# A change to a kernel

A Trainium2 kernel in raw Bass. Each change is traced through the code before it is run; then its result is given, and at the end why.

## The inputs

From the reference program:

~~~python
kernel_name = 'mk_xattn_ffn_d2_seqx_r8_9a0997'
~~~

The reference program's inputs, by name, type and shape:

~~~text
x: float32 [8, 256, 128]
ctx_1024: float32 [8, 256, 128]
L0_xattn_wq: float32 [128, 128]
L0_xattn_bq: float32 [128]
L0_xattn_wk: float32 [128, 128]
L0_xattn_bk: float32 [128]
L0_xattn_wv: float32 [128, 128]
L0_xattn_bv: float32 [128]
L0_xattn_wo: float32 [128, 128]
L0_xattn_bo: float32 [128]
L0_ffn_w1: float32 [512, 128]
L0_ffn_conv_w: float32 [512, 1, 3]
L0_ffn_conv_b: float32 [512]
L0_ffn_w2: float32 [128, 512]
L1_xattn_Wq: float32 [128, 1024]
L1_xattn_bq: float32 [1024]
L1_xattn_Wk: float32 [128, 1024]
L1_xattn_bk: float32 [1024]
L1_xattn_Wv: float32 [128, 1024]
L1_xattn_bv: float32 [1024]
L1_xattn_Wo: float32 [1024, 128]
L1_xattn_bo: float32 [128]
L1_ffn_gate_kernel: float32 [128, 16]
L1_ffn_gate_bias: float32 [16]
L1_ffn_w_gate: float32 [16, 128, 64]
L1_ffn_w_up: float32 [16, 128, 64]
L1_ffn_w_down: float32 [16, 64, 128]
L1_ffn_sw_gate: float32 [128, 128]
L1_ffn_sw_up: float32 [128, 128]
L1_ffn_sw_down: float32 [128, 128]
~~~

## The kernel

This version passes the check below. Parts that the changes do not touch are left out, as marked.

~~~python
from contextlib import ExitStack
import numpy as np
import concourse.bass as bass
from concourse import mybir
F32 = mybir.dt.float32
BF16 = mybir.dt.bfloat16
ALU = mybir.AluOpType
ACT = mybir.ActivationFunctionType
AX = mybir.AxisListType
P = 128
B, S = 8, 256
T = S // P
H0, D0 = 16, 8
WIN = 64
NB = S // WIN
KEYS = 2 * WIN
QT = 32
KT = WIN + QT
# ... lines 19 to 25 stand in the diff
E, M1 = 16, 64
EC = E * M1 // P
MC = EC + 1
RING = 3
# ... lines 30 to 34 left out
MASKED = -1e30
GONE = -1e30
PICKED = -2e30
SCALE0 = float(D0) ** -0.5
# ... lines 39 to 45 stand in the diff
         "q1_max": 1, "q1_clip": 1, "q1_rec": 1, "q1_s": 1, "q1_inv": 1, "q1_big": 2, "q1_int": 1, "q1T_ps": 1, "q1b_ps": 1,
         "q1T_sb": 1, "q1b_sb": 1, "h_ps": 2, "h_sb": 2, "c_mid": HC, "c_left": HC, "c_all": HC, "th": 2, "silu": 2,
# ... lines 48 to 53 left out
for _p in ("l1", "l2", "l3", "l4"):
    COUNT.update({_p + "_st": T, _p + "_mv": T, _p + "_ve": 1, _p + "_rs": 1, _p + "_xn": T})
def layers_kernel(nc, a, out):
    ctx = ExitStack()
    with ctx:
        def sb(name, shape, dt=F32):
            return ctx.enter_context(nc.sbuf_tensor(name, shape, dt))
# ... lines 61 to 67 stand in the diff
        s_setp = ctx.enter_context(nc.semaphore("s_setp"))
        s_seta = ctx.enter_context(nc.semaphore("s_seta"))
        s_gate2 = ctx.enter_context(nc.semaphore("s_gate2"))
        s_bias = ctx.enter_context(nc.semaphore("s_bias"))
        s_rows = ctx.enter_context(nc.semaphore("s_rows"))
        def have(eng, name, b, k=None):
            n = COUNT[name]
            if isinstance(b, int):
                if b >= 0:
                    eng.wait_ge(sem[name], b * n + (n if k is None else k + 1))
            else:
                eng.wait_ge(sem[name], b * n + (n if k is None else k + 1))
        w0 = sb("w0_s", [P, 4, P])
        wq, wk, wv, wo = (w0[:, i, :] for i in range(4))
        columns = sb("columns_s", [P, 3 + 4 * HC + 3 * C1])
        bq, bk, bv = (columns[:, i:i + 1] for i in range(3))
        cw = columns[:, 3:3 + 3 * HC].rearrange("p (c k) -> p c k", k=3)
        cb = columns[:, 3 + 3 * HC:3 + 4 * HC]
# ... lines 86 to 107 stand in the diff
        repg, repe = sb("repg", [P, T, 8]), sb("repe", [P, T, 8])
# ... lines 109 to 115 stand in the diff
        lve = {p: sb(p + "_ve_s", [P, T]) for p in xn}
        lrs = {p: sb(p + "_rs_s", [P, T]) for p in xn}
        xnT = sb("xnT", [P, S])
# ... lines 119 to 126 stand in the diff
        PT = sb("PT", [P, 2, H0, WIN])
        rden = sb("rden_s", [P, S])
        oT = sb("oT", [P, S])
        x1, x1k = sb("x1_s", [P, T, P]), sb("x1k_s", [P, T, P])
        am1, cl1, rc1, s1, iv1 = (sb(n, [P, T]) for n in ("am1", "cl1", "rc1", "s1", "iv1"))
        big1 = sb("big1", [P, T, P])
# ... lines 133 to 141 stand in the diff
        x2 = sb("x2_s", [P, T, P])
        x2res = sb("x2res_s", [P, T, P])
        ctxn = sb("ctxn", [P, T, P])
        G = sb("G", [P, P])
        PG = sb("PG", [P, H1, P])
# ... lines 147 to 160 left out
        cparts = sb("cparts", [P, T, PARTS, 32], BF16)
        cT = sb("cT", [96, S], BF16)
# ... lines 163 to 169 stand in the diff
        F = [ps(f"F{i}", [P, 512]) for i in range(2)]
        MB = [ps(f"M{i}", [P, 512]) for i in range(3)]
        R = [MB[0], MB[1], F[0]]
        CB = [MB[2][:, :], O[:, :, :].rearrange("p a s -> p (a s)")]
        Y = F[1]
# ... lines 175 to 180 stand in the diff
        MOE_LOADS = [(gk, "gk"), (mg, "mg"), (mu, "mu"), (md, "md")]
        N_L0 = 16 * 3
        N_FFN = 16 * len(FFN_LOADS)
# ... lines 184 to 192 stand in the diff
        def wait_made(eng, sem_, steps, name):
            eng.wait_ge(sem_, len(steps) - steps[::-1].index(name))
        SV_WQ = 3 + C1
# ... lines 196 to 201 left out
        def _(sp):
            def load_x(b):
                have(sp, "xres", b - 1)
                have(sp, "l1_xn", b - 1)
                sp.dma_start(x_s[:, :, :], a["x"][b].rearrange("(t p) d -> p t d", p=P)).then_inc(sem["x_in"], 16)
            def load_ctxT(b):
                have(sp, "v_ps", b - 1)
                sp.dma_start(ctxT[:, WIN:], a["ctxT"][b]).then_inc(sem["ctxT_in"], 16)
# ... lines 210 to 232 stand in the diff
            load_x(0)
            load(sp, "l0", [(w0, "w0"), (columns, "columns")])
# ... lines 235 to 278 stand in the diff
        def _(pool):
            done = [0]
            def step(ins):
                assert done[0] < len(CONSTS)
                done[0] += 1
                ins.then_inc(s_const, 1)
                pool.wait_ge(s_const, done[0])
            def make_idents():
                for m_, name in ((ident, "ident"), (identb, "identb")):
                    wait_made(pool, s_fill, FILLS, name)
# ... lines 289 to 312 stand in the diff
                    m_ = pick[32 * k:32 * k + 32, :, :, :]
                    step(pool.affine_select(out=m_, in_=m_, compare_op=ALU.is_equal, fill=0.0, base=0,
                                            pattern=[[-2, EC], [-1, 2], [0, M1]], channel_multiplier=1))
                assert done[0] == len(CONSTS), done[0]
            def norm(p, b):
                have(pool, p + "_mv", b)
                pool.tensor_tensor(lve[p][:, :], lmv[p][:, :, 1], eps[:, :], ALU.add).then_inc(sem[p + "_ve"], 1)
                have(pool, p + "_ve", b)
                have(pool, p + "_xn", b - 1)
                pool.tensor_tensor(lrs[p][:, :], lve[p][:, :], mhalf[:, :], ALU.pow).then_inc(sem[p + "_rs"], 1)
# ... lines 323 to 327 left out
            def split_rem(b):
                have(pool, "qk_sb", b)
                pool.tensor_tensor(rem[:, :, :], qk[:, :, :], parts[:, 0, :, :], ALU.subtract).then_inc(sem["split_r"], 1)
            def split_low(b):
                have(pool, "split_mid", b)
                pool.tensor_tensor(parts[:, 2, :, :], rem[:, :, :], parts[:, 1, :, :], ALU.subtract)\
                    .then_inc(sem["parts"], 1)
# ... lines 335 to 345 left out
            def iteration(t, stage1=True, stage2=True, nxt=True, nxt2=True):
                if nxt:
                    split_rem(t + 1)
                    split_low(t + 1)
                if stage2:
                    norm("l3", t - 1)
                    residual2(t - 1)
                    norm("l4", t - 1)
                if stage1:
                    norm("l2", t)
                if nxt:
                    residual(t + 1)
                if stage2:
                    weigh(t - 1)
                if nxt2:
                    norm("l1", t + 2)
# ... lines 362 to 371 left out
            pool.wait_ge(loaded["sums"], N_SUMS)
# ... lines 373 to 379 left out
        def _(act):
            def front(b):
                have(act, "xnT_ps", b)
                have(act, "qk_ps", b - 1)
                nc.scalar.activation(xnT[:, :], proj_bank(b)[:, 0:S], ACT.Copy).then_inc(sem["xnT_sb"], 1)
            def proj(b):
# ... lines 386 to 404 stand in the diff
                    have(act, "st_ps", b, k)
                    have(act, "pv_ps", b, n - 2) if n >= 2 else have(act, "pv_ps", b - 1, n + 2)
                    nc.scalar.activation(PT[:, n % 2, 8 * (k % 2):8 * (k % 2) + 8, :].rearrange("p h q -> p (h q)"),
                                         A[k % 2][:, :], ACT.Exp).then_inc(sem["probs"], 1)
# ... lines 409 to 418 left out
            def ffn_mid(b):
                for c in range(HC):
# ... lines 421 to 423 left out
                    nc.scalar.activation(hc[:, c, :], hs[:, c, 1:S + 1], ACT.Identity, bias=cb[:, c:c + 1],
                                         scale=cw[:, c, 1:2]).then_inc(sem["c_mid"], 1)
            def ffn_tanh(b, half):
# ... lines 427 to 429 left out
                nc.scalar.activation(th[:, 2 * half:2 * half + 2, :], hc[:, 2 * half:2 * half + 2, :], ACT.Tanh, scale=0.5)\
                    .then_inc(sem["th"], 1)
# ... lines 432 to 444 left out
            def attend(b):
                have(act, "x3T_ps", b)
                have(act, "a_ps", b - 1)
                nc.scalar.activation(x3T[:, :], MB[1][:, 0:S], ACT.Copy, bias=1.0).then_inc(sem["x3T_sb"], 1)
# ... lines 449 to 452 left out
            def logits(b):
                have(act, "lg_ps", b)
                have(act, "gate", b - 1)
                nc.scalar.activation(lth[:, :, :].rearrange("p t e -> p (t e)"), MB[1][:, 0:T * E], ACT.Tanh,
                                     scale=0.5).then_inc(sem["lg_th"], 1)
            def experts(b, c):
                have(act, "gu_ps", b, c)
                have(act, "m_a", b, c - RING) if c >= RING else have(act, "m_a", b - 1)
                nc.scalar.activation(gth[:, c % RING, :], R[c % RING][:, 0:S], ACT.Tanh, scale=0.5)\
                    .then_inc(sem["g_th"], 1)
# ... lines 463 to 467 left out
            def moe(b):
# ... lines 469 to 481 left out
            act.wait_ge(loaded["l0"], N_L0)
            nc.scalar.activation(bqs[:, :], bq, ACT.Copy, scale=SCALE0).then_inc(s_seta, 1)
            act.wait_ge(s_seta, 1)
            def setup():
                for k in range(8):
                    r, odd = k // 2, k % 2
                    act.wait_ge(s_setp, (1, 2, 4, 5)[r])
                    dst = (AT if r < 2 else BV)[:, 8 * (r % 2) + odd:8 * (r % 2) + 8:2, :]
                    nc.scalar.activation(dst, (MB if r % 2 == 0 else F)[odd][:, :].rearrange("p (h j) -> p h j", j=P), ACT.Copy, scale=SCALE1 if k < 4 else 1.0)\
                        .then_inc(s_seta, 1)
            def iteration(t, stage1=True, stage2=True, nxt=True):
                if stage2:
                    ffn_in(t - 1)
                if nxt:
                    front(t + 1)
                if stage2:
                    ffn_mid(t - 1)
                if stage1:
                    exps(t, 0, 2)
                if stage2:
                    ffn_tanh(t - 1, 0)
                if stage1:
                    exps(t, 2, 4)
                if stage2:
                    ffn_tanh(t - 1, 1)
                if nxt:
                    proj(t + 1)
                if stage1:
                    exps(t, 4, 6)
                if nxt:
                    split_mid(t + 1)
                if stage1:
# ... lines 514 to 522 stand in the diff
                    attend(t - 1)
                if stage1:
                    gram_values(t, 0)
                    gram_values(t, 1)
                    gram_values(t, 2)
                if stage2:
                    tokens4(t - 1)
                if stage1:
                    gram_values(t, 3)
                if stage2:
                    logits(t - 1)
                    experts(t - 1, 0)
                    experts(t - 1, 1)
                if stage2:
                    moe(t - 1)
            front(0)
            proj(0)
# ... lines 540 to 550 stand in the diff
            iteration(B - 1, nxt=False)
            iteration(B, stage1=False, nxt=False)
        @block.tensor
        def _(pe):
# ... lines 555 to 560 left out
            def values_proj(b):
                have(pe, "ctxT_in", b)
                have(pe, "probs", b - 1)
                for n in range(NB):
                    last = pe.matmul(A[0][:, P * n:P * n + P], ctxT[:, WIN * n:WIN * n + KEYS], wv,
                                     start=True, stop=True)
                last.then_inc(sem["v_ps"], 1)
            def qk_proj(b):
                have(pe, "xnT_sb", b)
# ... lines 570 to 576 stand in the diff
                    t, hg = k // 4, k % 4
                    bank = A[(k + 1) % 2]
                    if k == 0:
                        have(pe, "qk_sb", b)
                        have(pe, "probs", b - 1)
                    elif k == 1:
# ... lines 583 to 602 stand in the diff
                if k == 1:
                    have(pe, "max_lo", b)
# ... lines 605 to 616 stand in the diff
                if n == 0:
# ... lines 618 to 622 left out
                for what in range(first, last):
                    for h in range(HG):
                        for g in range(H0 // HG):
                            w = V[:, n, g, h, :] if what == 0 else denom[:, h, :]
                            c = 2 * WIN * what + WIN * (n % 2)
                            tile = pe.matmul(OV[n // 2][32 * g:32 * g + 32, c:c + WIN], w,
                                             PT[:, n % 2, HG * g + h, :], start=(h == 0), stop=(h == HG - 1),
                                             skip_group_check=True)
# ... lines 631 to 730 left out
            def gate_up(b, c):
# ... lines 732 to 737 left out
                bank = R[c % RING]
# ... lines 739 to 758 left out
            def down(b, c):
# ... lines 760 to 763 left out
                for t in range(T):
                    last = pe.matmul(Y[:, P * t:P * t + P], inter[:, c, P * t:P * t + P], md[:, c, :],
# ... lines 766 to 775 stand in the diff
                gate_up(b, 3)
                scores(2)
                gate_up(b, 4)
                scores(3)
                turn_weights(b)
                gate_up(b, 5)
                combine(b, 0)
                combine(b, 1)
                scores(4)
                gate_up(b, 6)
                down(b, 0)
                combine(b, 2)
                scores(5)
                down(b, 1)
                gate_up(b, 7)
                down(b, 2)
                combine(b, 3)
                down(b, 3)
                scores(6)
                gate_up(b, 8)
                down(b, 4)
                scores(7)
                down(b, 5)
                down(b, 6)
                if rows is not None:
                    max_rows(rows)
                down(b, 7)
                down(b, 8)
            def setup_bo():
                pe.matmul(O[:, 0, 0:P], bv.broadcast_to([P, P]), wo, start=True, stop=True).then_inc(s_bias, 1)
            def setup_products(first, last):
                pe.wait_ge(loaded["keys"], 16) if first == 0 else pe.wait_ge(loaded["l1"], N_L1)
# ... lines 808 to 820 left out
            def setup_scales():
                pe.wait_ge(s_setv, SV_ABS)
                wait_made(pe, s_fill, FILLS, "denom_own")
                pe.matmul(MB[2][:, 0:2], ones[:, :], wabs[:, :], start=True, stop=True).then_inc(s_setp, 1)
# ... lines 825 to 832 left out
            def setup_sum_rows():
                pe.wait_ge(s_setv, SV_ROWS)
                for k in range(8):
                    src = AT if k < 4 else BV
                    bank = MB[k % 2]
                    if k >= 2:
                        pe.wait_ge(s_setv, SV_ROWS + k - 1)
# ... lines 840 to 846 stand in the diff
                    ffn_up(t - 1)
                    mix(t - 1, 2, 5)
                if nxt:
# ... lines 850 to 852 left out
                if stage2:
# ... lines 854 to 877 stand in the diff
                    values(t, 2)
# ... lines 879 to 881 left out
                if stage1:
# ... lines 883 to 900 left out
                if stage1:
                    gram_values(t, 3)
                if stage2:
                    logits(t - 1)
# ... lines 905 to 915 stand in the diff
            pe.wait_ge(loaded["l0"], N_L0)
            values_proj(0)
# ... lines 918 to 936 stand in the diff
            setv = [0]
            def step(ins):
                setv[0] += 1
                ins.then_inc(s_setv, 1)
# ... lines 941 to 948 left out
            def norm_apply(p, src, b):
                have(dve, p + "_rs", b)
                for t in range(T):
                    v.tensor_scalar(xn[p][:, t, :], src[:, t, :], lmv[p][:, t, 0:1], lrs[p][:, t:t + 1],
                                    ALU.subtract, ALU.mult).then_inc(sem[p + "_xn"], 1)
# ... lines 954 to 959 left out
            def values_in(b):
# ... lines 961 to 963 left out
                dst = V[:, :, :, :, :].rearrange("p n g h c -> p (n g) (h c)")
                for h in range(HG):
                    ins = v.tensor_copy(dst[:, :, (HG * D0 + D0) * h:(HG * D0 + D0) * h + D0], src[:, :, h, :])
                ins.then_inc(sem["v_sb"], 1)
            def row_max(b, k):
                t, hg = k // 4, k % 4
                have(dve, "s_ps", b, k)
                if k == 0:
                    have(dve, "maxT_ps", b - 1)
                v.tensor_reduce(mx[:, HG * hg:HG * hg + HG, t], A[(k + 1) % 2][:, 0:HG * KT]
                                .rearrange("p (h c) -> p h c", c=KT), AX.X, ALU.max).then_inc(sem["rowmax"], 1)
            def max_parts(b):
                have(dve, "maxT_ps", b)
                have(dve, "max_rows", b - 1)
                v.tensor_scalar(nhl[:, 0, :], A[1][0:H0 * T, 0:P], -1.0, None, ALU.mult).then_inc(sem["max_hi"], 1)
                have(dve, "max_hi", b)
                v.scalar_tensor_tensor(out=nhl[:, 1, :], in0=A[1][0:H0 * T, 0:P], scalar=-1.0, in1=nhl[:, 0, :],
                                       op0=ALU.mult, op1=ALU.subtract).then_inc(sem["max_lo"], 1)
            def attn_out(b, half):
                have(dve, "pv_ps", b, 2 * half + 1)
                cols = slice(2 * WIN * half, 2 * WIN * half + 2 * WIN)
                v.reciprocal(rden[:, cols], OV[half][:, 2 * WIN:4 * WIN]).then_inc(sem["rden"], 1)
                have(dve, "rden", b, half)
                if half == 0:
                    have(dve, "op_ps", b - 1)
                v.tensor_tensor(oT[:, cols], OV[half][:, 0:2 * WIN], rden[:, cols], ALU.mult).then_inc(sem["o_div"], 1)
# ... lines 990 to 1002 left out
            def ffn_quant(b):
# ... lines 1004 to 1011 left out
                v.tensor_scalar(s1[:, :], rc1[:, :], 127.0, None, ALU.mult).then_inc(sem["q1_s"], 1)
# ... lines 1013 to 1020 left out
            def ffn_take(b):
                have(dve, "q1b_sb", b)
                have(dve, "c_all", b - 1)
                for f in range(2):
                    have(dve, "h_ps", b, f)
                    v.tensor_tensor(hs[:, 2 * f:2 * f + 2, 1:S + 1], F[f][:, :].rearrange("p (c s) -> p c s", c=2),
                                    q1b[:, None, :].broadcast_to([P, 2, S]), ALU.mult).then_inc(sem["h_sb"], 1)
            def ffn_conv(b, half):
                for c in (2 * half, 2 * half + 1):
                    have(dve, "c_mid", b, c)
                    v.scalar_tensor_tensor(out=hc[:, c, :], in0=hs[:, c, 0:S], scalar=cw[:, c, 0:1], in1=hc[:, c, :],
                                           op0=ALU.mult, op1=ALU.add).then_inc(sem["c_left"], 1)
                for c in (2 * half, 2 * half + 1):
                    have(dve, "c_left", b, c)
                    v.scalar_tensor_tensor(out=hc[:, c, :], in0=hs[:, c, 2:S + 2], scalar=cw[:, c, 2:3],
                                           in1=hc[:, c, :], op0=ALU.mult, op1=ALU.add).then_inc(sem["c_all"], 1)
            def ffn_silu(b, half):
                cs = slice(2 * half, 2 * half + 2)
                have(dve, "th", b, half)
                v.scalar_tensor_tensor(out=hc[:, cs, :], in0=th[:, cs, :], scalar=1.0, in1=hc[:, cs, :], op0=ALU.add,
                                       op1=ALU.mult).then_inc(sem["silu"], 1)
            def ffn_quant2(b):
# ... lines 1043 to 1054 left out
                v.tensor_scalar(s2[:, :], rc2[:, :], 127.0, None, ALU.mult).then_inc(sem["q2_s"], 1)
# ... lines 1056 to 1067 left out
            def add2(b):
# ... lines 1069 to 1072 left out
                for t in range(T):
                    v.scalar_tensor_tensor(out=x2[:, t, :], in0=F[1][:, P * t:P * t + P], scalar=iv2[:, t:t + 1],
                                           in1=x1k[:, t, :], op0=ALU.mult, op1=ALU.add).then_inc(sem["x2"], 1)
# ... lines 1076 to 1090 left out
            def route(b, rows, quant):
# ... lines 1092 to 1096 left out
                def link(ins, wait=True):
# ... lines 1098 to 1101 left out
                    if wait and n[0] < COUNT["gate"]:
# ... lines 1103 to 1124 left out
                for t in range(T):
                    ins = v.tensor_tensor(emask[:, t, 0:E].rearrange("p (g e) -> p g e", g=GROUPS),
# ... lines 1127 to 1147 left out
                v.tensor_tensor(cr1[:, :, :], comb[:, :, :], cparts[:, :, 0, 0:E], ALU.subtract).then_inc(s_gate2, 1)
                dve.wait_ge(s_gate2, 3 * b + 1)
                v.tensor_copy(cparts[:, :, 1, 0:E], cr1[:, :, :]).then_inc(s_gate2, 1)
                dve.wait_ge(s_gate2, 3 * b + 2)
                v.tensor_tensor(cr2[:, :, :], cr1[:, :, :], cparts[:, :, 1, 0:E], ALU.subtract).then_inc(s_gate2, 1)
# ... lines 1153 to 1155 left out
            def gate(b, c):
# ... lines 1157 to 1159 left out
                v.scalar_tensor_tensor(out=ga[:, c % RING, :], in0=gth[:, c % RING, :], scalar=1.0,
                                       in1=R[c % RING][:, 0:S], op0=ALU.add, op1=ALU.mult).then_inc(sem["m_a"], 1)
            def gate_by_up(b, c):
# ... lines 1163 to 1166 left out
                else:
                    v.scalar_tensor_tensor(out=inter[:, c, :], in0=ga[:, c % RING, :], scalar=0.5,
                                           in1=R[c % RING][:, S:2 * S], op0=ALU.mult, op1=ALU.mult).then_inc(sem["m_b"], 1)
# ... lines 1170 to 1174 left out
            made = []
            def put(name, ap, value):
                made.append(name)
                v.memset(ap, value).then_inc(s_fill, 1)
            def fill_first():
                put("mhalf", mhalf[:, :], -0.5)
                put("eps", eps[:, :], LN_EPS)
                put("pad", ctxT[:, 0:WIN], 0.0)
# ... lines 1183 to 1193 stand in the diff
                put("pick", pick[:, :, :, :], 1.0)
                put("cparts", cparts[:, :, :, :], 0.0)
                wait_made(dve, s_fill, FILLS, "cparts")
                for h in range(HG):
                    put("denom_own", denom[:, h, D0 * h:D0 * h + D0], 1.0)
# ... lines 1199 to 1202 left out
            def setup_queries():
                dve.wait_ge(loaded["queries"], 16)
# ... lines 1205 to 1213 left out
            def setup_magnitudes():
                dve.wait_ge(loaded["ffn"], N_FFN)
# ... lines 1216 to 1225 left out
            def setup_weights():
                for i, w_ in enumerate((w1, w2)):
                    step(v.tensor_scalar(w_[:, :], w_[:, :], wrec[:, i:i + 1], MAGIC, ALU.mult, ALU.add))
                dve.wait_ge(s_setv, setv[0])
                for w_ in (w1, w2):
                    step(v.tensor_scalar(w_[:, :], w_[:, :], MAGIC, 1.0, ALU.subtract, ALU.min))
                dve.wait_ge(s_setv, setv[0])
                for w_, q_ in ((w1, w1q), (w2, w2q)):
                    step(v.tensor_scalar(q_[:, :], w_[:, :], -1.0, None, ALU.max))
                step(v.memset(hs[:, :, 0:1], 0.0))
                step(v.memset(hs[:, :, S + 1:S + 2], 0.0))
                for r_ in (gsum, emask, repg, repe):
                    step(v.memset(r_[:, :, :], GONE))
                step(v.memset(bkd[:, :, :], 0.0))
                step(v.memset(bvd[:, :, :], 0.0))
                dve.wait_ge(s_setv, setv[0])
                for d_, b_ in ((bkd, bk1), (bvd, bv1)):
                    flat = d_[:, :, :].rearrange("p c h -> p (c h)")
                    for half in range(2):
                        rows = slice(D1 * half, D1 * half + D1)
                        step(v.tensor_copy(flat[rows, half:half + (H1 + 2) * (C1 - 1) + 1:H1 + 2], b_[rows, :]))
                dve.wait_ge(loaded["sums"], N_SUMS)
                step(v.tensor_reduce(csum[:, :], ctx_all[:, :, :], AX.X, ALU.add))
# ... lines 1249 to 1260 left out
            def setup_rows():
                dve.wait_ge(s_rows, 16 * 2 * B)
# ... lines 1263 to 1266 left out
            def iteration(t, stage1=True, stage2=True, nxt=True, nxt2=True, second=False):
# ... lines 1268 to 1271 left out
                if second:
                    setup_rows()
                    dve.wait_ge(loaded["moe"], N_MOE)
# ... lines 1275 to 1336 left out
            dve.wait_ge(loaded["l0"], N_L0)
# ... lines 1338 to 1392 left out
~~~

## The check

Each version is built for the chip and then run in the instruction-level simulator with its race detector on. The run must end, and the outputs must be finite and agree with the reference within bounds. A version can fail by a data race, a semaphore race, a deadlock, NaN or inf, wrong values, a read of memory that it has not written, or a refusal by the build. The simulator fills memory that was never written with NaN and refuses most reads of bytes that still belong to an earlier tile. The race detector takes semaphore waits and drains, with what follows from them, as order. Queue order serves between TensorE's matmuls and transposes, except in the row-tile case below; on another engine it does not order a compute instruction's write after an earlier compute instruction's read, whatever the distance. It also counts as data races, when nothing orders them, two engines on one PSUM bank and 32-partition quadrant, reads included; two matmuls from different row tiles of one tiling mode into one bank and quadrant; and two Pool instructions in which different Q7 cores both read or both write the same 16 partitions, the cores being counted from each operand's start partition. A wait on an engine's compute instruction covers its earlier compute instructions. Most reads of SBUF or PSUM bytes last written under another tensor's name are refused, padding included.

## Change 1, to the kernel above

~~~diff
--- before.py
+++ after.py
@@ -19,7 +19,13 @@
 HG = 4
 PARTS = 3
 COMBOS = [(0, 0), (0, 1), (1, 0), (0, 2), (2, 0), (1, 1)]
-ROWS = len(COMBOS) * D0
+MROWS = WIN
+PROWS = MROWS + len(COMBOS) * D0
+KROWS = PROWS + 2
+KE = WIN
+QC = KE + S
+KO = QC + S
+QKC = KO + S
 HC = 4
 H1, D1 = 16, 64
 C1 = H1 * D1 // P
@@ -39,7 +45,7 @@
 SCALE1 = float(D1) ** -0.5
 INPUTS = ["x", "ctx", "ctxT", "w0", "columns", "bo", "w1", "w2", "Wq", "Wk", "Wv", "Wo", "bo1",
           "gk", "gb", "mg", "mu", "md"]
-COUNT = {"x_in": 16, "ctxT_in": 16, "ctx_in": 16, "qk_rows": 16 * 2 * len(COMBOS), "max_rows": 32, "out_st": 16,
+COUNT = {"x_in": 16, "ctxT_in": 16, "ctx_in": 16, "qk_rows": 16 * 16, "max_rows": 32, "out_st": 16,
          "xres": 1, "xnT_ps": 1, "xnT_sb": 1, "qk_ps": 1, "qk_sb": 4, "split_r": 1, "split_mid": 1, "parts": 1,
          "v_ps": 1, "v_sb": 1, "s_ps": 8, "rowmax": 8, "maxT_ps": 1, "max_hi": 1, "max_lo": 1,
          "st_ps": 8, "probs": 8, "pv_ps": NB, "rden": 2, "o_div": 2, "op_ps": 1, "x1": 1, "x1_kept": 1,
@@ -61,7 +67,7 @@
         def ps(name, shape, dt=F32):
             return ctx.enter_context(nc.psum_tensor(name, shape, dt))
         sem = {n: ctx.enter_context(nc.semaphore(n)) for n in COUNT}
-        loaded = {n: ctx.enter_context(nc.semaphore("ld_" + n)) for n in ("l0", "queries", "keys", "ffn", "l1", "sums", "moe")}
+        loaded = {n: ctx.enter_context(nc.semaphore("ld_" + n)) for n in ("l0", "masks", "queries", "keys", "ffn", "l1", "sums", "moe")}
         s_fill = ctx.enter_context(nc.semaphore("s_fill"))
         s_const = ctx.enter_context(nc.semaphore("s_const"))
         s_setv = ctx.enter_context(nc.semaphore("s_setv"))
@@ -86,22 +92,28 @@
         bq1, bk1, bv1 = (columns[:, 3 + 4 * HC + C1 * i:3 + 4 * HC + C1 * i + C1] for i in range(3))
         bqs = sb("bqs", [P, 1])
         bo, bo1 = sb("bo_s", [P, P]), sb("bo1_s", [P, P])
-        w1, w2 = sb("w1_s", [P, HC * P]), sb("w2_s", [P, HC * P])
+        hs = sb("hs", [P, HC, S + 2])
+        hs_flat = hs[:, :, :].rearrange("p c s -> p (c s)")
+        w1, w2 = hs_flat[:, 0:HC * P], hs_flat[:, HC * P:2 * HC * P]
+        hct = sb("hct", [P, 2, HC, S])
+        hc, th = hct[:, 0, :, :], hct[:, 1, :, :]
+        inter = sb("inter", [P, MC, S])
         w1q, w2q = sb("w1q", [P, HC * P], BF16), sb("w2q", [P, HC * P], BF16)
         wabs, wmean, wrec = sb("wabs", [P, 2]), sb("wmean", [P, 2]), sb("wrec", [P, 2])
-        Wq, Wk, Wv, Wo = (sb(n, [P, C1, P]) for n in ("Wq_s", "Wk_s", "Wv_s", "Wo_s"))
+        Wq, Wk = (sb(n, [P, C1, P]) for n in ("Wq_s", "Wk_s"))
+        Wv, Wo = (hct[:, i, :, :].rearrange("p c (a j) -> p (c a) j", a=2) for i in range(2))
         qsum, qshift = sb("qsum", [P, C1]), sb("qshift", [P, C1])
         bkd, bvd = sb("bkd", [P, C1, H1]), sb("bvd", [P, C1, H1])
         AT, BV = sb("AT", [P, H1, P]), sb("BV", [P, H1, P])
         csum = sb("csum", [P, B])
-        uflat, pflat = sb("uflat", [B, H1 * P]), sb("pflat", [B, H1 * P])
+        uflat = inter[0:B, 0:H1 * P // S, :].rearrange("p c s -> p (c s)")
+        pflat = hct[0:B, :, :, :].rearrange("p a c s -> p (a c s)")
         urow, prow = sb("urow", [H1, B, P]), sb("prow", [H1, B, P])
         arow, brow, brow_n = sb("arow", [H1, P]), sb("brow", [H1, P]), sb("brow_n", [H1, P])
         gk, gb, gbh = sb("gk_s", [P, E]), sb("gb_s", [P, E]), sb("gbh", [P, E])
         mg, mu, md = (sb(n, [P, MC, P]) for n in ("mg_s", "mu_s", "md_s"))
         ident, identb, ones = sb("ident", [P, P]), sb("identb", [P, P], BF16), sb("ones", [P, P])
-        mask_s = sb("mask_s", [P, T, KT], BF16)
-        mask_t = sb("mask_t", [P, 2, WIN], BF16)
+        mrows = sb("mrows", [MROWS, QKC], BF16)
         denom = sb("denom", [P, HG, HG * D0])
         pick = sb("pick", [96, EC, 2, M1], BF16)
         mhalf, eps = sb("mhalf", [P, T]), sb("eps", [P, T])
@@ -109,7 +121,7 @@
         x_s = sb("x_s", [P, T, P])
         xres = sb("xres_s", [P, T, P])
         ctxT = sb("ctxT_s", [P, WIN + S])
-        ctx_all = sb("ctx_all", [P, B, S])
+        ctx_all = inter[:, 0:B, :]
         xn = {p: sb(p + "_xn_s", [P, T, P]) for p in ("l1", "l2", "l3", "l4")}
         lst = {p: sb(p + "_st_s", [P, T, 6]) for p in xn}
         lmv = {p: sb(p + "_mv_s", [P, T, 2]) for p in xn}
@@ -119,8 +131,7 @@
         qk = sb("qk", [P, 2, S])
         rem = sb("rem", [P, 2, S])
         parts = sb("parts_s", [P, PARTS, 2, S], BF16)
-        Q = sb("Q", [ROWS + 2, H0, S], BF16)
-        K = sb("K", [ROWS + 2, H0, WIN + S], BF16)
+        QK = [sb(f"QK{i}", [KROWS, H0, QKC], BF16) for i in range(2)]
         V = sb("V", [P, NB, H0 // HG, HG, HG * D0])
         mx = sb("mx", [P, H0, T])
         nhl = sb("nhl", [H0 * T, 2, P], BF16)
@@ -133,9 +144,6 @@
         int1 = sb("int1", [P, T, P], BF16)
         q1T = sb("q1T", [P, S], BF16)
         q1b = sb("q1b", [P, S])
-        hs = sb("hs", [P, HC, S + 2])
-        hc = sb("hc", [P, HC, S])
-        th = sb("th_s", [P, HC, S])
         am2, cl2, rc2, s2, iv2 = (sb(n, [P, T]) for n in ("am2", "cl2", "rc2", "s2", "iv2"))
         q2b = sb("q2b", [P, S])
         int2 = sb("int2", [P, HC, S], BF16)
@@ -163,7 +171,6 @@
         gth = sb("gth", [P, RING, S])
         ga = sb("ga", [P, RING, S])
         cbs = sb("cbs", [P, 4, S])
-        inter = sb("inter", [P, MC, S])
         y = sb("y", [P, T, P])
         A = [ps(f"A{i}", [P, 512]) for i in range(2)]
         O = ps("O", [P, 2, S])
@@ -175,6 +182,8 @@
         OV = [O[:, 0, :], MB[2][:, 0:S]]
         def proj_bank(b):
             return A[1] if isinstance(b, int) and b == 0 else MB[1]
+        def key_column(q0):
+            return q0 if q0 // WIN % 2 == 0 else KO - WIN + q0
         block = ctx.enter_context(nc.Block())
         FFN_LOADS = [(w1, "w1"), (w2, "w2")]
         L1_LOADS = [(Wv, "Wv"), (Wo, "Wo")]
@@ -184,9 +193,10 @@
         N_L1 = 16 * len(L1_LOADS)
         N_SUMS = 16 * 2
         N_MOE = 16 * (len(MOE_LOADS) + 1)
-        FILLS = ["mhalf", "eps", "pad", "ident", "identb", "K_empty", "mask_s", "mask_t", "K", "V", "denom", "ones",
-                 "pick", "cparts"] + ["denom_own"] * HG
-        CONSTS = ["ident", "identb"] + ["mask_s"] * 10 + ["mask_t"] * 3 + ["pick"] * PARTS
+        FILLS = ["mhalf", "eps", "pad", "ident", "identb", "mrows", "mrows_pad"] + ["QK"] * 4 + ["V", "denom",
+                 "ones", "pick", "cparts"] + ["denom_own"] * HG
+        CONSTS = ["ident", "identb"] + ["mrows"] * 5 + ["pick"] * PARTS
+        N_MASKS = 16 * 2
         def load(eng, group, tensors):
             for t_, n in tensors:
                 eng.dma_start(t_[tuple([slice(None)] * len(t_.shape))], a[n]).then_inc(loaded[group], 16)
@@ -210,23 +220,26 @@
             def load_ctx(b):
                 have(sp, "g_ps", b - 1)
                 sp.dma_start(ctxn[:, :, :], a["ctx"][b].rearrange("(t p) d -> p t d", p=P)).then_inc(sem["ctx_in"], 16)
-            def spread_parts(b):
-                have(sp, "st_ps", b - 1)
-                for part, made in enumerate(("qk_sb", "split_mid", "parts")):
-                    have(sp, made, b, 0)
-                    for c, (pq, _) in enumerate(COMBOS[:-1]):
-                        if pq == part:
-                            sp.dma_start(Q[D0 * c:D0 * c + D0, :, :], parts[:, pq, 0, :]).then_inc(sem["qk_rows"], 16)
-                    if part == 0:
-                        have(sp, "qk_sb", b, 1)
-                    for c, (_, pk) in enumerate(COMBOS[:-1]):
+            def spread_parts(b, o):
+                have(sp, "st_ps", b - 2)
+                have(sp, "qk_sb", b, 1)
+                for part, made in enumerate((None, "split_mid", "parts")):
+                    if made:
+                        have(sp, made, b)
+                    for c, (pq, pk) in enumerate(COMBOS):
+                        rows = slice(MROWS + D0 * c, MROWS + D0 * c + D0)
+                        if pq == part and pk == part:
+                            sp.dma_start(QK[o][rows, :, KE:KO], parts[:, part, :, :]).then_inc(sem["qk_rows"], 16)
+                        elif pq == part:
+                            sp.dma_start(QK[o][rows, :, QC:KO], parts[:, part, 1, :]).then_inc(sem["qk_rows"], 16)
+                        elif pk == part:
+                            sp.dma_start(QK[o][rows, :, KE:QC], parts[:, part, 0, :]).then_inc(sem["qk_rows"], 16)
                         if pk == part:
-                            sp.dma_start(K[D0 * c:D0 * c + D0, :, WIN:], parts[:, pk, 1, :])\
-                                .then_inc(sem["qk_rows"], 16)
-            def spread_max(b):
+                            sp.dma_start(QK[o][rows, :, KO:QKC], parts[:, part, 0, :]).then_inc(sem["qk_rows"], 16)
+            def spread_max(b, o):
                 have(sp, "max_lo", b)
                 for part in range(2):
-                    sp.dma_start(Q[ROWS + part:ROWS + part + 1, :, :], nhl[:, part, :]).then_inc(sem["max_rows"], 16)
+                    sp.dma_start(QK[o][PROWS + part, :, QC:KO], nhl[:, part, :]).then_inc(sem["max_rows"], 16)
             def store(b):
                 have(sp, "out_sb", b)
                 sp.dma_start(out[b].rearrange("(t p) d -> p t d", p=P), y[:, :, :]).then_inc(sem["out_st"], 16)
@@ -235,44 +248,49 @@
             sp.dma_start(bo[:, :], a["bo"].partition_broadcast(P)).then_inc(loaded["l0"], 16)
             wait_made(sp, s_fill, FILLS, "pad")
             load_ctxT(0)
-            wait_made(sp, s_fill, FILLS, "K")
+            wait_made(sp, s_const, CONSTS, "mrows")
+            for qk_ in QK:
+                sp.dma_start(qk_[0:MROWS, :, :], mrows[:, None, :].broadcast_to([MROWS, H0, QKC]))\
+                    .then_inc(loaded["masks"], 16)
+            wait_made(sp, s_fill, FILLS, "QK")
             def regroup():
                 sp.wait_ge(s_setv, SV_ROWS + 8)
                 for src, dst in ((uflat, urow), (pflat, prow)):
                     for b_ in range(B):
                         sp.dma_start(dst[:, b_, :], src[b_:b_ + 1, :]).then_inc(s_rows, 16)
-            def iteration(t, nxt=True, nxt2=True, stage2=True):
+            def iteration(t, o, nxt=True, nxt2=True, stage2=True):
                 if nxt:
-                    spread_parts(t + 1)
+                    spread_parts(t + 1, 1 - o)
                 if nxt2:
                     load_x(t + 2)
                     load_ctxT(t + 2)
                 if nxt:
                     load_ctx(t + 1)
                 if nxt:
-                    spread_max(t + 1)
+                    spread_max(t + 1, 1 - o)
                 if stage2:
                     store(t - 1)
-            spread_parts(0)
+            spread_parts(0, 0)
             sp.dma_start(bo1[:, :], a["bo1"].partition_broadcast(P)).then_inc(loaded["sums"], 16)
             sp.dma_start(ctx_all[:, :, :], a["ctxT"].rearrange("b p s -> p b s")).then_inc(loaded["sums"], 16)
             load_x(1)
             load_ctxT(1)
             load_ctx(0)
-            spread_max(0)
-            spread_parts(1)
+            spread_max(0, 0)
+            spread_parts(1, 1)
             load_x(2)
             load_ctxT(2)
             load_ctx(1)
             load(sp, "moe", MOE_LOADS)
             sp.dma_start(gb[:, :], a["gb"].partition_broadcast(P)).then_inc(loaded["moe"], 16)
             regroup()
-            spread_max(1)
-            iteration(1)
-            with sp.Fori(2, B - 2) as t:
-                iteration(t)
-            iteration(B - 2, nxt2=False)
-            iteration(B - 1, nxt=False, nxt2=False)
+            spread_max(1, 1)
+            iteration(1, 1)
+            with sp.Fori(1, B // 2 - 1) as i:
+                iteration(i * 2, 0)
+                iteration(i * 2 + 1, 1)
+            iteration(B - 2, 0, nxt2=False)
+            iteration(B - 1, 1, nxt=False, nxt2=False)
             store(B - 1)
             have(sp, "out_st", B - 1)
         @block.gpsimd
@@ -289,24 +307,20 @@
                     step(pool.affine_select(out=m_[:, :], in_=m_[:, :], compare_op=ALU.not_equal, fill=1.0, base=0,
                                             pattern=[[-1, P]], channel_multiplier=1))
             def make_masks():
-                wait_made(pool, s_fill, FILLS, "mask_s")
-                for j in range(P // QT):
-                    m_ = mask_s[QT * j:QT * j + QT, :, :]
+                def blocks(c0, n, step_):
+                    return mrows[:, c0:c0 + S].rearrange("p (n c) -> p n c", c=WIN)[:, 0:n * step_:step_, :]
+                wait_made(pool, s_fill, FILLS, "mrows")
+                odd_upper = mrows[:, KO:QKC].rearrange("p (n c) -> p n c", c=WIN)[:, 1:NB:2, :]
+                for m_ in (blocks(KE, 2, 2), odd_upper):
                     step(pool.affine_select(out=m_, in_=m_, compare_op=ALU.is_ge, fill=MASKED, base=0,
-                                            pattern=[[0, T], [1, KT]], channel_multiplier=-1))
-                    step(pool.affine_select(out=m_, in_=m_, compare_op=ALU.is_ge, fill=MASKED, base=WIN,
-                                            pattern=[[0, T], [-1, KT]], channel_multiplier=1))
-                    if QT * j < WIN:
-                        m_ = mask_s[QT * j:QT * j + QT, 0, :]
-                        step(pool.affine_select(out=m_, in_=m_, compare_op=ALU.is_ge, fill=MASKED, base=QT * j - WIN,
-                                                pattern=[[1, KT]], channel_multiplier=0))
-                wait_made(pool, s_fill, FILLS, "mask_t")
-                step(pool.affine_select(out=mask_t[:, :, :], in_=mask_t[:, :, :], compare_op=ALU.is_ge, fill=MASKED,
-                                        base=0, pattern=[[0, 2], [-1, WIN]], channel_multiplier=1))
-                step(pool.affine_select(out=mask_t[:, :, :], in_=mask_t[:, :, :], compare_op=ALU.is_ge, fill=MASKED,
-                                        base=WIN, pattern=[[0, 2], [1, WIN]], channel_multiplier=-1))
-                step(pool.affine_select(out=mask_t[:, 0, :], in_=mask_t[:, 0, :], compare_op=ALU.is_ge, fill=MASKED,
-                                        base=-WIN, pattern=[[0, WIN]], channel_multiplier=1))
+                                            pattern=[[0, 2], [-1, WIN]], channel_multiplier=1))
+                for m_ in (blocks(KE + WIN, 1, 1), blocks(KO, 2, 2)):
+                    n = m_.shape[1]
+                    step(pool.affine_select(out=m_, in_=m_, compare_op=ALU.is_ge, fill=MASKED, base=0,
+                                            pattern=[[0, n], [1, WIN]], channel_multiplier=-1))
+                m_ = blocks(QC, NB, 1)
+                step(pool.affine_select(out=m_, in_=m_, compare_op=ALU.not_equal, fill=1.0, base=0,
+                                        pattern=[[0, NB], [-1, WIN]], channel_multiplier=1))
             def make_pick():
                 wait_made(pool, s_fill, FILLS, "pick")
                 for k in range(PARTS):
@@ -386,19 +400,13 @@
                 have(act, "qk_ps", b)
                 have(act, "qk_rows", b - 1)
                 for high in (True, False):
-                    for i, (bias, scale) in enumerate(((bqs[:, :], SCALE0), (bk, 1.0))):
+                    for i, (bias, scale) in enumerate(((bk, 1.0), (bqs[:, :], SCALE0))):
                         nc.scalar.activation(parts[:, 0, i, :] if high else qk[:, i, :],
-                                             proj_bank(b)[:, S * i:S * i + S],
+                                             proj_bank(b)[:, S * (1 - i):S * (1 - i) + S],
                                              ACT.Identity, bias=bias, scale=scale).then_inc(sem["qk_sb"], 1)
             def split_mid(b):
                 have(act, "split_r", b)
                 nc.scalar.activation(parts[:, 1, :, :], rem[:, :, :], ACT.Copy).then_inc(sem["split_mid"], 1)
-            def spread_mid(b, i):
-                have(act, "split_mid", b)
-                have(act, "st_ps", b - 1)
-                c = len(COMBOS) - 1
-                dst = Q[D0 * c:D0 * c + D0, :, :] if i == 0 else K[D0 * c:D0 * c + D0, :, WIN:]
-                act.dma_start(dst, parts[:, 1, i, :]).then_inc(sem["qk_rows"], 16)
             def exps(b, first, last):
                 for k in range(first, last):
                     n = k // 2
@@ -514,9 +522,6 @@
                     exps(t, 6, 2 * NB)
                 if stage2:
                     ffn_out(t - 1)
-                if nxt:
-                    spread_mid(t + 1, 0)
-                    spread_mid(t + 1, 1)
                 if stage1:
                     gram(t)
                 if stage2:
@@ -540,11 +545,9 @@
             load(act, "ffn", FFN_LOADS)
             load(act, "l1", L1_LOADS)
             split_mid(0)
-            wait_made(act, s_fill, FILLS, "K")
-            spread_mid(0, 0)
-            spread_mid(0, 1)
             setup()
             iteration(0, stage2=False)
+            act.wait_ge(s_rows, 16 * 2 * B)
             iteration(1)
             with act.Fori(2, B - 1) as t:
                 iteration(t)
@@ -570,7 +573,7 @@
                 bank = proj_bank(b)
                 pe.matmul(bank[:, 0:S], wq, xnT[:, :], start=True, stop=True)
                 pe.matmul(bank[:, S:2 * S], wk, ctxT[:, WIN:], start=True, stop=True).then_inc(sem["qk_ps"], 1)
-            def row_scores(b, first, last):
+            def row_scores(b, o, first, last):
                 if first == 0:
                     have(pe, "qk_rows", b)
                 for k in range(first, last):
@@ -583,20 +586,20 @@
                         have(pe, "v_sb", b)
                     else:
                         have(pe, "rowmax", b, k - 2)
-                    pe.matmul(bank[:, 0:HG * KT], identb[:, :], mask_s[:, t:t + 1, :].broadcast_to([P, HG, KT]),
-                              start=True, stop=False, skip_group_check=True)
                     for h in range(HG):
                         for j in range(P // QT):
                             q0 = P * t + QT * j
+                            k0 = key_column(q0)
                             tile = pe.matmul(bank[QT * j:QT * j + QT, KT * h:KT * h + KT],
-                                             Q[0:ROWS, HG * hg + h, q0:q0 + QT], K[0:ROWS, HG * hg + h, q0:q0 + KT],
-                                             start=False, stop=(h == HG - 1), skip_group_check=True)
+                                             QK[o][0:PROWS, HG * hg + h, QC + q0:QC + q0 + QT],
+                                             QK[o][0:PROWS, HG * hg + h, k0:k0 + KT],
+                                             start=True, stop=True, skip_group_check=True)
                     tile.then_inc(sem["s_ps"], 1)
             def max_rows(b):
                 have(pe, "rowmax", b)
                 pe.transpose(A[1][0:H0 * T, 0:P], mx[:, :, :].rearrange("p h t -> p (h t)"), ident[:, :])\
                     .then_inc(sem["maxT_ps"], 1)
-            def key_scores(b, k):
+            def key_scores(b, o, k):
                 n, half = k // 2, k % 2
                 if k == 0:
                     have(pe, "max_rows", b)
@@ -605,12 +608,10 @@
                 if k >= 2:
                     have(pe, "probs", b, k - 2)
                 bank = A[k % 2]
-                pe.matmul(bank[:, :], identb[:, :], mask_t[:, min(n, 1):min(n, 1) + 1, :].broadcast_to([P, 8, WIN]),
-                          start=True, stop=False, skip_group_check=True)
+                k0, q0 = key_column(WIN * n), QC + WIN * n
                 for h in range(8):
-                    last = pe.matmul(bank[:, WIN * h:WIN * h + WIN], K[:, 8 * half + h, WIN * n:WIN * n + KEYS],
-                                     Q[:, 8 * half + h, WIN * n:WIN * n + WIN], start=False, stop=(h == 7),
-                                     skip_group_check=True)
+                    last = pe.matmul(bank[:, WIN * h:WIN * h + WIN], QK[o][:, 8 * half + h, k0:k0 + KEYS],
+                                     QK[o][:, 8 * half + h, q0:q0 + WIN], start=True, stop=True, skip_group_check=True)
                 last.then_inc(sem["st_ps"], 1)
             def values(b, n, first=0, last=2):
                 have(pe, "probs", b, 2 * n + 1)
@@ -766,10 +767,10 @@
                                      start=(c == 0 and t == 0), stop=(c == MC - 1), skip_group_check=True)
                 if c == MC - 1:
                     last.then_inc(sem["y_ps"], 1)
-            def experts(b, rows):
+            def experts(b, rows, o):
                 def scores(k):
                     if rows is not None:
-                        row_scores(rows, k, k + 1)
+                        row_scores(rows, o, k, k + 1)
                 scores(0)
                 gate_up(b, 2)
                 scores(1)
@@ -840,7 +841,7 @@
                     pe.matmul(bank[0:B, :], csum[:, :], src[:, 4 * (k % 4):4 * (k % 4) + 4, :], start=True, stop=True)\
                         .then_inc(s_setp, 1)
                 pe.wait_ge(s_setv, SV_ROWS + 8)
-            def iteration(t, stage1=True, stage2=True, nxt=True):
+            def iteration(t, o, stage1=True, stage2=True, nxt=True):
                 if stage2:
                     ffn_in(t - 1)
                     mix(t - 1, 0, 2)
@@ -854,24 +855,24 @@
                     mix(t - 1, 5, 8)
                 if stage1:
                     for k in range(2):
-                        key_scores(t, k)
+                        key_scores(t, o, k)
                 if stage2:
                     mix(t - 1, 8, 12)
                 if stage1:
                     for k in range(2, 4):
-                        key_scores(t, k)
+                        key_scores(t, o, k)
                 if nxt:
                     qk_proj(t + 1)
                 if stage1:
                     values(t, 0)
-                    key_scores(t, 4)
-                    key_scores(t, 5)
+                    key_scores(t, o, 4)
+                    key_scores(t, o, 5)
                 if stage2:
                     ffn_turn(t - 1)
                 if stage1:
                     values(t, 1)
-                    key_scores(t, 6)
-                    key_scores(t, 7)
+                    key_scores(t, o, 6)
+                    key_scores(t, o, 7)
                 if stage2:
                     ffn_scale(t - 1)
                 if stage1:
@@ -905,11 +906,11 @@
                     gate_up(t - 1, 0)
                     gate_up(t - 1, 1)
                 if stage2:
-                    experts(t - 1, t + 1 if nxt else None)
+                    experts(t - 1, t + 1 if nxt else None, 1 - o)
                 elif nxt:
                     wait_made(pe, s_const, CONSTS, "pick")
                     setup_sum_rows()
-                    row_scores(t + 1, 0, 8)
+                    row_scores(t + 1, 1 - o, 0, 8)
                     max_rows(t + 1)
             wait_made(pe, s_const, CONSTS, "identb")
             front(0)
@@ -918,19 +919,21 @@
             qk_proj(0)
             setup_bo()
             setup_products(0, 2)
-            wait_made(pe, s_const, CONSTS, "mask_t")
-            row_scores(0, 0, 8)
+            pe.wait_ge(loaded["masks"], N_MASKS)
+            row_scores(0, 0, 0, 8)
             max_rows(0)
             setup_scales()
             setup_products(2, 4)
             setup_bias_rows()
             pe.wait_ge(s_setv, SV_SCALES)
-            iteration(0, stage2=False)
-            iteration(1)
-            with pe.Fori(2, B - 1) as t:
-                iteration(t)
-            iteration(B - 1, nxt=False)
-            iteration(B, stage1=False, nxt=False)
+            iteration(0, 0, stage2=False)
+            iteration(1, 1)
+            with pe.Fori(1, B // 2 - 1) as i:
+                iteration(i * 2, 0)
+                iteration(i * 2 + 1, 1)
+            iteration(B - 2, 0)
+            iteration(B - 1, 1, nxt=False)
+            iteration(B, 0, stage1=False, nxt=False)
         @block.vector
         def _(dve):
             v = nc.vector
@@ -1183,11 +1186,12 @@
                 put("ident", ident[:, :], 0.0)
                 put("identb", identb[:, :], 0.0)
             def fill_masks():
-                put("K_empty", K[:, :, 0:WIN], 0.0)
-                put("mask_s", mask_s[:, :, :], 0.0)
-                put("mask_t", mask_t[:, :, :], 0.0)
+                put("mrows", mrows[:, WIN:], 0.0)
+                put("mrows_pad", mrows[:, 0:WIN], MASKED)
+                for qk_ in QK:
+                    put("QK", qk_[MROWS:KROWS, :, 0:WIN], 0.0)
+                    put("QK", qk_[96:KROWS, :, WIN:], 1.0)
             def fill_rest():
-                put("K", K[32:ROWS + 2, :, WIN:], 1.0)
                 put("V", V[:, :, :, :, :], 0.0)
                 put("denom", denom[:, :, :], 0.0)
                 put("ones", ones[:, :], 1.0)
~~~

### Trace

1. Hunks in order.
- Constants: MROWS=64, PROWS=112, KROWS=114, KE=64, QC=320, KO=576, QKC=832.
- COUNT: `qk_rows` becomes 256. A semaphore `ld_masks` is added.
- Tensors: `w1`, `w2` become views of `hs`; `hc`, `th`, `Wv`, `Wo`, `pflat` views of `hct`; `uflat`, `ctx_all` views of `inter`. `mrows` replaces `mask_s` and `mask_t`; two `QK` buffers replace `Q` and `K`.
- FILLS, CONSTS and N_MASKS follow. `key_column` is new.
- SP: `spread_parts` and `spread_max` take a buffer index; loops go by pairs.
- Pool: `make_masks` is rewritten on `mrows`.
- ACT: k is stored before q; `spread_mid` is removed; a wait on `s_rows` is added before `iteration(1)`.
- PE: mask matmuls are removed; `o` is threaded through.
- DVE: the mask fills change.

2. Space. Added: 2 x 16 x 832 x 2 = 53248 bytes for QK and 1664 for `mrows`. Removed: Q 8192, K 10240, masks 640, w1 and w2 4096, Wv and Wo 8192, uflat and pflat 16384, ctx_all 8192, in all 55936. The total falls by 1024 bytes, so space closes.

3. View shapes. `hs_flat` has 4 x 258 = 1032 elements; `w1` takes 0..511 and `w2` 512..1023. `Wv` is c in 4, a in 2, j in 128, with strides 256 and 128, which merge to [P, 8, 128]. `pflat` is 2 x 4 x 256 = 2048 and `uflat` 8 x 256 = 2048, both H1*P. Inside each group the views keep one tensor name, so the rule on bytes last written under another name is not touched.

4. Counts. Combos (0,0) and (1,1) give two DMAs each: KE:KO and KO:QKC. The other four give three each. 2 + 12 + 2 = 16, which meets `16 * 16`. CONSTS has five `mrows` steps; `make_masks` issues 2 + 2 + 1 = 5. FILLS lists `mrows`, `mrows_pad` and four `QK`, and `fill_masks` puts them in that order. These agree.

5. Mask layout, tried for n = 0..3. For n=0, k0=0: columns 0..63 are the pad (MASKED through `mrows_pad`), 64..127 are key block 0, given the own-window triangle by `blocks(KE, 2, 2)`. For n=2, k0=128: block 1 is previous (`blocks(KE + WIN, 1, 1)`), block 2 own. For n=1, k0=576: KO block 0 previous, block 1 own (`odd_upper`). For n=3, k0=704: blocks 2 and 3. A row-score tile at q0=96 reads from 608, which is key 32, equal to q0-64. The identity in QC picks the mask row by q mod 64. The layout is sound.

6. Fills against DMAs on QK. Rows 0..63 come from the mask DMAs, rows 64..113 at columns 0..63 from the zero memset, rows 96..113 from column 64 on from the 1.0 memset. Rows 64..95 come from `spread_parts`, as combos 0 to 3. SP waits on `"QK"` before `spread_parts(0, 0)`, and PE waits `loaded["masks"]` and `qk_rows`. Max rows 112 and 113 hold 1.0 in the key columns, and the QC columns are overwritten by `spread_max`. Memsets starting at 64 (50 rows) and 96 (18 rows) stay within the array. No unwritten byte is read.

7. Double buffer. `spread_parts(b, o)` waits `st_ps` of b-2, the last user of that buffer. PE runs iteration(0, 0), (1, 1), then 2i with 0 and 2i+1 with 1 for i in 1, 2, then 6 with 0 and 7 with 1. Row scores for t+1 use 1-o. SP's `iteration(t, o)` spreads t+1 into 1-o. The parities agree on first, middle and last trips.

8. Score matmuls with `start=True` on every one. The Trainium skill's PSUM page says that `first_mm` clears bits and not data over a bank and quadrant. Each output is now a single complete product in its own columns, so a later clear loses nothing.

9. The alias of `w1`, `w2` and `hs`: who else writes `hs` during setup? `setup_weights`, untouched by the diff, has in one contiguous printed run:
`step(v.tensor_scalar(q_[:, :], w_[:, :], -1.0, None, ALU.max))` for w1, then w2,
`step(v.memset(hs[:, :, 0:1], 0.0))`,
`step(v.memset(hs[:, :, S + 1:S + 2], 0.0))`.
The row stride of `hs` is 258, so the first memset writes elements 0, 258, 516, 774, and the second 257, 515, 773, 1031. The read of `w1` covers 0..511, hence 0, 257 and 258. The read of `w2` covers 512..1023, hence 515, 516, 773 and 774. Before the change these were separate tensors.

10. Does anything order those writes after the reads? The printed `step` counts and does `ins.then_inc(s_setv, 1)`; the explicit `dve.wait_ge(s_setv, setv[0])` lines between phases are the waits. The last before these reads follows the `ALU.subtract, ALU.min` pair, so it orders the clamp's write of `w_` before the read. The next comes only after the memsets of `bkd` and `bvd`. Between the `ALU.max` reads and the `hs` memsets there is none. The check states that on an engine other than TensorE queue order does not order a write after an earlier read, whatever the distance. The Vector page likewise refuses to treat the DRAIN between operations as a visibility fence. This is a write-after-read race on `hs`, present on every schedule, since both instructions sit unconditionally in one stream.

11. Remaining places. `ctx_all` shares bytes with `uflat`: the reduce into `csum` precedes the products that fill `uflat`, and those products read `csum` through PE, so its completion must be waited for; the uflat copies themselves are in lines left out. `pflat` overwrites `Wv` and `Wo`; PE's `SV_ROWS` wait comes after the product stages, but the copies are left out as well. ACT writes `hc` in `ffn_mid` only from `iteration(1)`, after `act.wait_ge(s_rows, 16 * 2 * B)`, so the regroup DMAs have finished reading `pflat`. DVE writes `inter` in a second iteration after `setup_rows`, which waits the same count. `QK[o][PROWS + part, :, QC:KO]` uses an integer row and names 16 x 256 elements, matching 32 x 128 in `nhl`; how the builder treats that index is not shown.

12. Weighing. The layout, counts and parities hold. The hs memsets after unfinished reads of `w1` and `w2` are a certain unordered pair under the stated detector rule, met during setup. The values would likely be right on an in-order engine, so no earlier wrong result hides it. The forecast is a data race reported on `hs` between DVE's `ALU.max` operations and its pad memsets.

Verdict before the run: it fails with a data race (chance of passing: 4 in 100).

### Result

The version was refused by the build.

~~~text
ValueError: I-90: neuron-cc cannot compile the DMA traced at kernel.py:242. Its destination access pattern on QK0 is [[832, 16], [128, 2], [1, 128]] ([step, count] in elements, after Bass reshaped it to match the other side), starting at element 1491264. Dim 0 has a step of 832, but dim 0 on SB visits partitions, which are 13312 elements apart in this tensor. To stay inside one partition, make that partition dim 0 with a count of 1 and put the steps in later dims, for example tile[p : p + 1, :].rearrange("o (a b) -> o a b", b=...). To visit several partitions, step a multiple of 13312 elements, or issue one DMA for each step of dim 0.
  line 1395, in kernel: r = run_bass_kernel_spmd(nc, [arrays], core_ids=[0])
~~~

## Trying a fix

The build refuses the DMA in `spread_max`. The change wrote `QK[o][PROWS + part, :, QC:KO]`; the integer drops the partition dimension, so dim 0 is the heads: step 832 (`QKC`), count 16. One partition holds 16 x 832 = 13312 elements, and 112 x 13312 + 320 = 1491264 is row `PROWS`, column `QC`. The repair must keep a partition dimension of count 1, as the old `ROWS + part:ROWS + part + 1` did. Two unordered pairs wait behind the refusal. Step 10 gives the `hs` memsets after the `ALU.max` reads. SP's mask DMAs read columns 0..63 of `mrows`, but the `mrows` steps in `CONSTS` follow only fill `mrows`, not the later `mrows_pad`; the wait for `QK` comes after the DMAs. Each needs one wait.

~~~diff
--- before.py
+++ after.py
@@ -240,5 +240,6 @@
                 have(sp, "max_lo", b)
                 for part in range(2):
-                    sp.dma_start(QK[o][PROWS + part, :, QC:KO], nhl[:, part, :]).then_inc(sem["max_rows"], 16)
+                    sp.dma_start(QK[o][PROWS + part:PROWS + part + 1, :, QC:KO], nhl[:, part, :])\
+                        .then_inc(sem["max_rows"], 16)
             def store(b):
                 have(sp, "out_sb", b)
@@ -250,4 +251,5 @@
             load_ctxT(0)
             wait_made(sp, s_const, CONSTS, "mrows")
+            wait_made(sp, s_fill, FILLS, "mrows_pad")
             for qk_ in QK:
                 sp.dma_start(qk_[0:MROWS, :, :], mrows[:, None, :].broadcast_to([MROWS, H0, QKC]))\
@@ -1237,4 +1239,5 @@
                 for w_, q_ in ((w1, w1q), (w2, w2q)):
                     step(v.tensor_scalar(q_[:, :], w_[:, :], -1.0, None, ALU.max))
+                dve.wait_ge(s_setv, setv[0])
                 step(v.memset(hs[:, :, 0:1], 0.0))
                 step(v.memset(hs[:, :, S + 1:S + 2], 0.0))
~~~

The slice keeps the partition step of 13312 in dim 0, and the old one-row slice already met the 32 x 128 source. The heads are now 832 apart, so the reshape to 128-element runs is the main risk. Both new waits ask for counts that earlier instructions supply, so no deadlock follows and no semaphore total or space changes. Left-out setup lines that use the shared bytes of `hct` and `inter` may still hide a race. Chance of passing: 66 in 100.

The patched version was refused by the build.

~~~text
ValueError: Unable to balance aps with more than 3 dims for APs QK0 and nhl with shapes [1, 16, 2, 128] and [32, 1, 1, 128]; aps [[13312, 1], [832, 16], [128, 2], [1, 128]] and [[256, 32], [1, 1], [1, 1], [1, 128]]
  line 1397, in kernel: layers_kernel(nc, a, out)
  line 211, in layers_kernel: @block.sync
  line 281, in _: spread_max(0, 0)
  line 242, in spread_max: sp.dma_start(QK[o][PROWS + part:PROWS + part + 1, :, QC:KO], nhl[:, part, :])\
~~~

### A second try, on top of the first

The slice cured the first fault: dim 0 of `QK0` is now [13312, 1]. The refused DMA hid a second limit. Its destination has 16 heads of 256 elements, 832 apart, while a partition of `nhl` supplies runs of only 128. Bass splits the destination to match, into [1, 16, 2, 128]: four dims, where the message allows three. The heads cannot merge with the halves, since 2 x 128 is not 832; in the old `Q` they touched. The transpose of `mx` as `p h t -> p (h t)` puts head h, tile t in row 2h + t of `nhl`. A repair must move one t per DMA: 16 source rows, 512 elements apart, to 16 runs of 128. That makes four DMAs of 16, so `max_rows` must count 64.

~~~diff
--- before.py
+++ after.py
@@ -46,5 +46,5 @@
 INPUTS = ["x", "ctx", "ctxT", "w0", "columns", "bo", "w1", "w2", "Wq", "Wk", "Wv", "Wo", "bo1",
           "gk", "gb", "mg", "mu", "md"]
-COUNT = {"x_in": 16, "ctxT_in": 16, "ctx_in": 16, "qk_rows": 16 * 16, "max_rows": 32, "out_st": 16,
+COUNT = {"x_in": 16, "ctxT_in": 16, "ctx_in": 16, "qk_rows": 16 * 16, "max_rows": 16 * 2 * T, "out_st": 16,
          "xres": 1, "xnT_ps": 1, "xnT_sb": 1, "qk_ps": 1, "qk_sb": 4, "split_r": 1, "split_mid": 1, "parts": 1,
          "v_ps": 1, "v_sb": 1, "s_ps": 8, "rowmax": 8, "maxT_ps": 1, "max_hi": 1, "max_lo": 1,
@@ -240,6 +240,7 @@
                 have(sp, "max_lo", b)
                 for part in range(2):
-                    sp.dma_start(QK[o][PROWS + part:PROWS + part + 1, :, QC:KO], nhl[:, part, :])\
-                        .then_inc(sem["max_rows"], 16)
+                    for t_ in range(T):
+                        sp.dma_start(QK[o][PROWS + part:PROWS + part + 1, :, QC + P * t_:QC + P * t_ + P],
+                                     nhl[t_:H0 * T:T, part, :]).then_inc(sem["max_rows"], 16)
             def store(b):
                 have(sp, "out_sb", b)
~~~

Each destination becomes [1, 16, 128], three dims with the partition first, and the source steps 512, two whole partitions. Both sides hold 2048 elements in the same head order. Printed waits on `max_rows` take their count from `COUNT`, so all four DMAs are awaited. Building the stepped partition slice is a small risk. A race in left-out setup lines over `hct` or `inter`, never yet simulated, is the larger one. Chance of passing: 68 in 100.

The patched version passed the check.

The pass confirms that one-row slices with one `t` per DMA build and that `max_rows` at 64 agrees with its waits; the patched version was not run on a chip. The fault is cured. Each buffer fill gives up two large row DMAs for four smaller ones. "A repair must move one t per DMA" is too strong: `nhl` with a head's 256 elements in one partition would serve. Neither added wait was tested alone.

## Why change 1 failed

Two rules decide the case. The first is in the build's message: dim 0 of an SBUF-side DMA pattern visits partitions. The Trainium skill's DMA page likewise says that the DGE takes the partition from dim 0 only. The old one-row slice of `Q` kept that dim.

The second rule showed once the slice was back: when Bass balances the two sides of a DMA, neither pattern may need more than three dims. The partition dim with its count of 1 is one of them. The heads and the runs inside a head take two more, so no room is left to cut those runs in half. In the old `Q` a head's 256 columns ended where the next head's began, so heads and halves merged into 32 runs of 128. The new `QKC` leaves a gap between heads, and the slice alone was therefore refused.

On a chip. The build refuses this version, so no program exists and nothing reaches a chip.

The trace in hindsight. Step 11 went wrong. It reached the line and checked only that 16 x 256 equals 32 x 128, then set the index aside: "how the builder treats that index is not shown". The printed lines were enough to doubt it: the removed destination kept a one-row slice, and the new one does not. Equal counts also hid the second refusal, since they say nothing of how many dims both sides need once cut into the same runs.

Step 12 fell with it. It ranked a race first, though a refusal by the build precedes any simulation.

Step 6 closed too early with "No unwritten byte is read". It did not ask what orders the fill `"mrows_pad"` before SP's mask DMAs; no printed wait did, and the patched version adds one. Whether a left-out line ordered them is not shown.

The race of steps 9 and 10 was never simulated. Its arithmetic recounts correctly: the `hs` memsets touch elements that the `ALU.max` operations read, with no wait printed between. In the kernel before the change `w1` and `w2` were tensors of their own. The patched version puts a wait between the reads and the memsets.

To carry over. When a DMA's SBUF operand changes its index or its layout, write out the [step, count] lists of both sides, cut into the same runs, and check that dim 0 still steps whole partitions and that no more than three dims are needed; equal element counts show neither.
